# DLRM tower with CIN layers: prologue reordering of gathers, embedding loads and weight staging, and a single-DMA embedding broadcast

A Trainium2 kernel in raw Bass, reviewed for correctness before it was run.

## The reference

~~~python
import numpy as np
import jax
import jax.numpy as jnp
def _softmax(x, axis=-1):
    return jax.nn.softmax(x, axis=axis)
def _gelu(x):
    return jax.nn.gelu(x, approximate=True)
def _silu(x):
    return jax.nn.silu(x)
def _sigmoid(x):
    return jax.nn.sigmoid(x)
def _layernorm(x, axis=-1, eps=1e-05):
    m = jnp.mean(x, axis=axis, keepdims=True)
    v = jnp.var(x, axis=axis, keepdims=True)
    return (x - m) / jnp.sqrt(v + eps)
def _scatter_add(tgt, idx, src, axis=0):
    return tgt.at[idx].add(src)
def _segment_sum(src, seg, n):
    return jax.ops.segment_sum(src, seg, n)
kernel_name = 'mk_dlrm_tower_d1_rec_r8_1a0ced'
def setup_inputs(seed: int=0):
    np.random.seed(seed)
    _w = jnp.asarray
    def _rec_inputs():
        import jax
        import jax.numpy as jnp
        _tk = jax.random.key(seed)
        dense_ctx = jax.random.normal(jax.random.fold_in(_tk, 190), (512, 16), jnp.float32)
        ids = jnp.stack([jax.random.randint(jax.random.fold_in(_tk, 200 + f), (512,), 0, v, jnp.int32) for f, v in enumerate([125000, 1250, 12500, 1000, 1250, 1000, 1000, 1000, 1250, 125000, 1250, 1250, 1000, 1250, 125000, 12500, 125000, 125000, 1250, 1000, 1250, 12500, 12500, 12500, 1250, 1250, 1000, 12500, 1000, 1250, 125000, 125000, 1250, 1000, 1250, 1250, 1250, 1000, 1250, 1250])], axis=1)
        tbl_0 = 0.05 * jax.random.normal(jax.random.fold_in(_tk, 500 + 0), (125000, 32), jnp.float32)
        tbl_1 = 0.05 * jax.random.normal(jax.random.fold_in(_tk, 500 + 1), (1250, 32), jnp.float32)
        tbl_2 = 0.05 * jax.random.normal(jax.random.fold_in(_tk, 500 + 2), (12500, 32), jnp.float32)
        tbl_3 = 0.05 * jax.random.normal(jax.random.fold_in(_tk, 500 + 3), (1000, 32), jnp.float32)
        tbl_4 = 0.05 * jax.random.normal(jax.random.fold_in(_tk, 500 + 4), (1250, 32), jnp.float32)
        tbl_5 = 0.05 * jax.random.normal(jax.random.fold_in(_tk, 500 + 5), (1000, 32), jnp.float32)
        tbl_6 = 0.05 * jax.random.normal(jax.random.fold_in(_tk, 500 + 6), (1000, 32), jnp.float32)
        tbl_7 = 0.05 * jax.random.normal(jax.random.fold_in(_tk, 500 + 7), (1000, 32), jnp.float32)
        tbl_8 = 0.05 * jax.random.normal(jax.random.fold_in(_tk, 500 + 8), (1250, 32), jnp.float32)
        tbl_9 = 0.05 * jax.random.normal(jax.random.fold_in(_tk, 500 + 9), (125000, 32), jnp.float32)
        tbl_10 = 0.05 * jax.random.normal(jax.random.fold_in(_tk, 500 + 10), (1250, 32), jnp.float32)
        tbl_11 = 0.05 * jax.random.normal(jax.random.fold_in(_tk, 500 + 11), (1250, 32), jnp.float32)
        tbl_12 = 0.05 * jax.random.normal(jax.random.fold_in(_tk, 500 + 12), (1000, 32), jnp.float32)
        tbl_13 = 0.05 * jax.random.normal(jax.random.fold_in(_tk, 500 + 13), (1250, 32), jnp.float32)
        tbl_14 = 0.05 * jax.random.normal(jax.random.fold_in(_tk, 500 + 14), (125000, 32), jnp.float32)
        tbl_15 = 0.05 * jax.random.normal(jax.random.fold_in(_tk, 500 + 15), (12500, 32), jnp.float32)
        tbl_16 = 0.05 * jax.random.normal(jax.random.fold_in(_tk, 500 + 16), (125000, 32), jnp.float32)
        tbl_17 = 0.05 * jax.random.normal(jax.random.fold_in(_tk, 500 + 17), (125000, 32), jnp.float32)
        tbl_18 = 0.05 * jax.random.normal(jax.random.fold_in(_tk, 500 + 18), (1250, 32), jnp.float32)
        tbl_19 = 0.05 * jax.random.normal(jax.random.fold_in(_tk, 500 + 19), (1000, 32), jnp.float32)
        tbl_20 = 0.05 * jax.random.normal(jax.random.fold_in(_tk, 500 + 20), (1250, 32), jnp.float32)
        tbl_21 = 0.05 * jax.random.normal(jax.random.fold_in(_tk, 500 + 21), (12500, 32), jnp.float32)
        tbl_22 = 0.05 * jax.random.normal(jax.random.fold_in(_tk, 500 + 22), (12500, 32), jnp.float32)
        tbl_23 = 0.05 * jax.random.normal(jax.random.fold_in(_tk, 500 + 23), (12500, 32), jnp.float32)
        tbl_24 = 0.05 * jax.random.normal(jax.random.fold_in(_tk, 500 + 24), (1250, 32), jnp.float32)
        tbl_25 = 0.05 * jax.random.normal(jax.random.fold_in(_tk, 500 + 25), (1250, 32), jnp.float32)
        tbl_26 = 0.05 * jax.random.normal(jax.random.fold_in(_tk, 500 + 26), (1000, 32), jnp.float32)
        tbl_27 = 0.05 * jax.random.normal(jax.random.fold_in(_tk, 500 + 27), (12500, 32), jnp.float32)
        tbl_28 = 0.05 * jax.random.normal(jax.random.fold_in(_tk, 500 + 28), (1000, 32), jnp.float32)
        tbl_29 = 0.05 * jax.random.normal(jax.random.fold_in(_tk, 500 + 29), (1250, 32), jnp.float32)
        tbl_30 = 0.05 * jax.random.normal(jax.random.fold_in(_tk, 500 + 30), (125000, 32), jnp.float32)
        tbl_31 = 0.05 * jax.random.normal(jax.random.fold_in(_tk, 500 + 31), (125000, 32), jnp.float32)
        tbl_32 = 0.05 * jax.random.normal(jax.random.fold_in(_tk, 500 + 32), (1250, 32), jnp.float32)
        tbl_33 = 0.05 * jax.random.normal(jax.random.fold_in(_tk, 500 + 33), (1000, 32), jnp.float32)
        tbl_34 = 0.05 * jax.random.normal(jax.random.fold_in(_tk, 500 + 34), (1250, 32), jnp.float32)
        tbl_35 = 0.05 * jax.random.normal(jax.random.fold_in(_tk, 500 + 35), (1250, 32), jnp.float32)
        tbl_36 = 0.05 * jax.random.normal(jax.random.fold_in(_tk, 500 + 36), (1250, 32), jnp.float32)
        tbl_37 = 0.05 * jax.random.normal(jax.random.fold_in(_tk, 500 + 37), (1000, 32), jnp.float32)
        tbl_38 = 0.05 * jax.random.normal(jax.random.fold_in(_tk, 500 + 38), (1250, 32), jnp.float32)
        tbl_39 = 0.05 * jax.random.normal(jax.random.fold_in(_tk, 500 + 39), (1250, 32), jnp.float32)
        _rk = jax.random.fold_in(_tk, 7)
        W_top1 = 0.049029 * jax.random.normal(jax.random.fold_in(_tk, 801), (416, 512), jnp.float32)
        W_top2 = 0.0441942 * jax.random.normal(jax.random.fold_in(_tk, 802), (512, 256), jnp.float32)
        W_top3 = 0.0625 * jax.random.normal(jax.random.fold_in(_tk, 803), (256, 1), jnp.float32)
        b_top1 = jnp.zeros((512,), jnp.float32)
        b_top2 = jnp.zeros((256,), jnp.float32)
        return (dense_ctx, ids, tbl_0, tbl_1, tbl_2, tbl_3, tbl_4, tbl_5, tbl_6, tbl_7, tbl_8, tbl_9, tbl_10, tbl_11, tbl_12, tbl_13, tbl_14, tbl_15, tbl_16, tbl_17, tbl_18, tbl_19, tbl_20, tbl_21, tbl_22, tbl_23, tbl_24, tbl_25, tbl_26, tbl_27, tbl_28, tbl_29, tbl_30, tbl_31, tbl_32, tbl_33, tbl_34, tbl_35, tbl_36, tbl_37, tbl_38, tbl_39, W_top1, b_top1, W_top2, b_top2, W_top3)
    dense_ctx, ids, tbl_0, tbl_1, tbl_2, tbl_3, tbl_4, tbl_5, tbl_6, tbl_7, tbl_8, tbl_9, tbl_10, tbl_11, tbl_12, tbl_13, tbl_14, tbl_15, tbl_16, tbl_17, tbl_18, tbl_19, tbl_20, tbl_21, tbl_22, tbl_23, tbl_24, tbl_25, tbl_26, tbl_27, tbl_28, tbl_29, tbl_30, tbl_31, tbl_32, tbl_33, tbl_34, tbl_35, tbl_36, tbl_37, tbl_38, tbl_39, W_top1, b_top1, W_top2, b_top2, W_top3 = _rec_inputs()
    def _L0_rec_setup():
        import jax, jax.numpy as jnp
        import numpy as np
        LAYER_SIZES = [200, 200, 200]
        key = jax.random.key(seed)
        ks = jax.random.split(key, 7)
        B, F, D = (256, 40, 32)
        field_nums = [F, 100, 100]
        inp = {'inputs': jax.random.normal(ks[0], (B, F, D), dtype=jnp.float32)}
        for i, size in enumerate(LAYER_SIZES):
            fan_in = field_nums[i] * F
            inp[f'W{i}'] = jax.random.normal(ks[1 + 2 * i], (size, fan_in), dtype=jnp.float32) * (1.0 / np.sqrt(fan_in))
            inp[f'b{i}'] = jnp.zeros((size,), dtype=jnp.float32)
        return inp
    _L0_rec_all = _L0_rec_setup()
    _L0_rec_in = {k: v for k, v in _L0_rec_all.items() if k in ('W0', 'b0', 'W1', 'b1', 'W2', 'b2')}
    del _L0_rec_all
    return {'dense_ctx': dense_ctx, 'ids': ids, 'tbl_0': tbl_0, 'tbl_1': tbl_1, 'tbl_2': tbl_2, 'tbl_3': tbl_3, 'tbl_4': tbl_4, 'tbl_5': tbl_5, 'tbl_6': tbl_6, 'tbl_7': tbl_7, 'tbl_8': tbl_8, 'tbl_9': tbl_9, 'tbl_10': tbl_10, 'tbl_11': tbl_11, 'tbl_12': tbl_12, 'tbl_13': tbl_13, 'tbl_14': tbl_14, 'tbl_15': tbl_15, 'tbl_16': tbl_16, 'tbl_17': tbl_17, 'tbl_18': tbl_18, 'tbl_19': tbl_19, 'tbl_20': tbl_20, 'tbl_21': tbl_21, 'tbl_22': tbl_22, 'tbl_23': tbl_23, 'tbl_24': tbl_24, 'tbl_25': tbl_25, 'tbl_26': tbl_26, 'tbl_27': tbl_27, 'tbl_28': tbl_28, 'tbl_29': tbl_29, 'tbl_30': tbl_30, 'tbl_31': tbl_31, 'tbl_32': tbl_32, 'tbl_33': tbl_33, 'tbl_34': tbl_34, 'tbl_35': tbl_35, 'tbl_36': tbl_36, 'tbl_37': tbl_37, 'tbl_38': tbl_38, 'tbl_39': tbl_39, 'W_top1': W_top1, 'b_top1': b_top1, 'W_top2': W_top2, 'b_top2': b_top2, 'W_top3': W_top3, 'L0_rec_W0': _L0_rec_in['W0'], 'L0_rec_b0': _L0_rec_in['b0'], 'L0_rec_W1': _L0_rec_in['W1'], 'L0_rec_b1': _L0_rec_in['b1'], 'L0_rec_W2': _L0_rec_in['W2'], 'L0_rec_b2': _L0_rec_in['b2']}
def reference(dense_ctx, ids, tbl_0, tbl_1, tbl_2, tbl_3, tbl_4, tbl_5, tbl_6, tbl_7, tbl_8, tbl_9, tbl_10, tbl_11, tbl_12, tbl_13, tbl_14, tbl_15, tbl_16, tbl_17, tbl_18, tbl_19, tbl_20, tbl_21, tbl_22, tbl_23, tbl_24, tbl_25, tbl_26, tbl_27, tbl_28, tbl_29, tbl_30, tbl_31, tbl_32, tbl_33, tbl_34, tbl_35, tbl_36, tbl_37, tbl_38, tbl_39, W_top1, b_top1, W_top2, b_top2, W_top3, L0_rec_W0, L0_rec_b0, L0_rec_W1, L0_rec_b1, L0_rec_W2, L0_rec_b2):
    import jax
    import jax.numpy as jnp
    def _L0_rec_ref(inputs, W0, b0, W1, b1, W2, b2):
        import jax, jax.numpy as jnp
        import numpy as np
        LAYER_SIZES = [200, 200, 200]
        params = [(W0, b0), (W1, b1), (W2, b2)]
        B, F, D = inputs.shape
        h = inputs
        outs = []
        n_layers = len(params)
        for i, (W, bias) in enumerate(params):
            x = jnp.einsum('bhd,bmd->bhmd', h, inputs).reshape(B, -1, D)
            y = jax.nn.relu(jnp.einsum('oi,bid->bod', W, x) + bias[None, :, None])
            if i != n_layers - 1:
                h, direct = jnp.split(y, 2, axis=1)
            else:
                direct = y
            outs.append(direct)
        result = jnp.concatenate(outs, axis=1)
        return result.sum(-1)
    e = jnp.stack([tbl_0[ids[:, 0]], tbl_1[ids[:, 1]], tbl_2[ids[:, 2]], tbl_3[ids[:, 3]], tbl_4[ids[:, 4]], tbl_5[ids[:, 5]], tbl_6[ids[:, 6]], tbl_7[ids[:, 7]], tbl_8[ids[:, 8]], tbl_9[ids[:, 9]], tbl_10[ids[:, 10]], tbl_11[ids[:, 11]], tbl_12[ids[:, 12]], tbl_13[ids[:, 13]], tbl_14[ids[:, 14]], tbl_15[ids[:, 15]], tbl_16[ids[:, 16]], tbl_17[ids[:, 17]], tbl_18[ids[:, 18]], tbl_19[ids[:, 19]], tbl_20[ids[:, 20]], tbl_21[ids[:, 21]], tbl_22[ids[:, 22]], tbl_23[ids[:, 23]], tbl_24[ids[:, 24]], tbl_25[ids[:, 25]], tbl_26[ids[:, 26]], tbl_27[ids[:, 27]], tbl_28[ids[:, 28]], tbl_29[ids[:, 29]], tbl_30[ids[:, 30]], tbl_31[ids[:, 31]], tbl_32[ids[:, 32]], tbl_33[ids[:, 33]], tbl_34[ids[:, 34]], tbl_35[ids[:, 35]], tbl_36[ids[:, 36]], tbl_37[ids[:, 37]], tbl_38[ids[:, 38]], tbl_39[ids[:, 39]]], axis=1)
    z = _L0_rec_ref(e, L0_rec_W0, L0_rec_b0, L0_rec_W1, L0_rec_b1, L0_rec_W2, L0_rec_b2)
    z = z.reshape(z.shape[0], -1)
    h = jnp.concatenate([z, dense_ctx], axis=1)
    h = jnp.maximum(h @ W_top1 + b_top1, 0.0)
    h = jnp.maximum(h @ W_top2 + b_top2, 0.0)
    y = h @ W_top3
    return y
_drawn_inputs = setup_inputs
def setup_inputs(seed=0):
    import zlib
    import numpy as np
    out = dict(_drawn_inputs(seed))
    spreads = {'b_top1': (0.0, 2.0),
     'b_top2': (0.0, 2.0),
     'L0_rec_b0': (0.0, 0.279),
     'L0_rec_b1': (0.0, 0.589),
     'L0_rec_b2': (0.0, 0.8)}
    factors = {'tbl_0': 8.0,
     'tbl_1': 8.0,
     'tbl_2': 8.0,
     'tbl_3': 8.0,
     'tbl_4': 8.0,
     'tbl_5': 8.0,
     'tbl_6': 8.0,
     'tbl_7': 8.0,
     'tbl_8': 8.0,
     'tbl_9': 8.0,
     'tbl_10': 8.0,
     'tbl_11': 8.0,
     'tbl_12': 8.0,
     'tbl_13': 8.0,
     'tbl_14': 8.0,
     'tbl_15': 8.0,
     'tbl_16': 8.0,
     'tbl_17': 8.0,
     'tbl_18': 8.0,
     'tbl_19': 8.0,
     'tbl_20': 8.0,
     'tbl_21': 8.0,
     'tbl_22': 8.0,
     'tbl_23': 8.0,
     'tbl_24': 8.0,
     'tbl_25': 8.0,
     'tbl_26': 8.0,
     'tbl_27': 8.0,
     'tbl_28': 8.0,
     'tbl_29': 8.0,
     'tbl_30': 8.0,
     'tbl_31': 8.0,
     'tbl_32': 8.0,
     'tbl_33': 8.0,
     'tbl_34': 8.0,
     'tbl_35': 8.0,
     'tbl_36': 8.0,
     'tbl_37': 8.0,
     'tbl_38': 8.0,
     'tbl_39': 8.0,
     'L0_rec_W0': 8.0,
     'L0_rec_W1': 8.0,
     'L0_rec_W2': 6.429,
     'dense_ctx': 8.0}
    for name, (base, spread) in spreads.items():
        noise = np.random.default_rng([zlib.crc32(name.encode()), seed]).standard_normal(out[name].shape)
        drawn = base * np.exp(spread * noise) if base else spread * noise
        out[name] = jnp.asarray(drawn.astype(out[name].dtype))
    for name, factor in factors.items():
        out[name] = (out[name] * factor).astype(out[name].dtype)
    return out
~~~

## The kernel before

This version passed the check below.

~~~python
from contextlib import ExitStack
import numpy as np
import concourse.bass as bass
from concourse import mybir
F32 = mybir.dt.float32
F32R = mybir.dt.float32r
I32 = mybir.dt.int32
ALU = mybir.AluOpType
ACT = mybir.ActivationFunctionType
P = 128
BATCH, FIELDS, DIM, DENSE = 512, 40, 32, 16
BLOCK_B = 16
COLS = BLOCK_B * DIM
BLOCKS = BATCH // BLOCK_B
HALF = 100
MAPS = 2 * HALF
DIST = 3
K0 = DIST * FIELDS
TILES0 = 7
K0_LAST = 2 * FIELDS + FIELDS // 2
PAIRS0 = (TILES0 + 1) // 2
WRAP = FIELDS // 2
ROWS_E = FIELDS + WRAP
GH, GM = 25, 5
K1 = GH * GM
HG, MG = HALF // GH, FIELDS // GM
SPREAD = [(0, 16), (16, GH - 16)]
TILES1 = HG * MG
PAIRS1 = TILES1 // 2
MP = MG // 2
PAIRS = PAIRS0 + 2 * PAIRS1
LEAD = PAIRS0 + PAIRS1
XBUF = 3
SBUFS = 3
assert PAIRS % XBUF == 0 and PAIRS % SBUFS == 0
GF = P // BLOCK_B
GATHERS = FIELDS // GF
WRITES = GATHERS + (WRAP + GF - 1) // GF
CHUNK = 4
CHUNKS = TILES1 // CHUNK
AHEAD = 3
PREP = [(1, _c) for _c in range(AHEAD)]
for _k in range(CHUNKS):
    PREP.append((2, _k))
    if _k + AHEAD < CHUNKS:
        PREP.append((1, _k + AHEAD))
STAGED = 3
ZC = 4
ZROWS = HALF + DENSE // ZC
EARLY = BATCH - BLOCK_B
H1T, H2T = 4, 2
TOP_LOADS = 6
def g1_bank(m):
    return (6, 7, 0, 1)[m]
def g2_bank(m):
    return (6, 7)[m]
OUT_BANK = 0
def build_tower(nc, ids, base, table, w0a, w0b, w1, w2, bias, wt1, bt1, wt2, bt2, wt3, dense, out, scratch):
    with ExitStack() as ctx:
        def sb(name, shape, dt=F32):
            return ctx.enter_context(nc.sbuf_tensor(name, shape, dt))
        def sem(name):
            return ctx.enter_context(nc.semaphore(name))
        wh = [sb("wh0", [P, TILES0, MAPS], F32R), sb("wh1", [P, TILES1, MAPS], F32R), sb("wh2", [P, TILES1, MAPS], F32R)]
        wl = [sb("wl0", [P, TILES0, MAPS], F32R), sb("wl1", [P, TILES1, MAPS], F32R), sb("wl2", [P, TILES1, MAPS], F32R)]
        x = sb("x", [P, XBUF, 2, COLS])
        xh = sb("xh", [P, SBUFS, 2, COLS], F32R)
        xl = sb("xl", [P, SBUFS, 2, COLS], F32R)
        e_rep = sb("e_rep", [P, MG, COLS])
        e_near = sb("e_near", [P, 1, COLS])
        e_far = sb("e_far", [P, TILES0, COLS])
        h_rep = [sb("h_rep1", [P, HG, COLS]), sb("h_rep2", [P, HG, COLS])]
        h = sb("h", [P, COLS])
        z = sb("z", [P, 4, BATCH])
        bias_sb = sb("bias_sb", [HALF, 6])
        ids_sb = sb("ids_sb", [P, BLOCKS * GATHERS], I32)
        base_sb = sb("base_sb", [P, GATHERS], I32)
        idx = sb("idx", [P, GATHERS], I32)
        rows = sb("rows", [P, GATHERS, DIM])
        bt1_sb = sb("bt1_sb", [P, H1T])
        bt2_sb = sb("bt2_sb", [P, H2T])
        wt3_sb = sb("wt3_sb", [P, H2T])
        ps = ctx.enter_context(nc.psum_tensor("ps", [P, 8, COLS], F32))
        w0a_st = h_rep[0][:, :, :].rearrange("p a n -> p (a n)")[:, 0:TILES0 * MAPS].rearrange("p (t o) -> p t o", o=MAPS)
        w0b_st = h_rep[1][:, :, :].rearrange("p a n -> p (a n)")[:, 0:TILES0 * MAPS].rearrange("p (t o) -> p t o", o=MAPS)
        w_st = [room.rearrange("p a n -> p (a n)")[:, 0:CHUNK * MAPS].rearrange("p (t o) -> p t o", o=MAPS)
                for room in (h_rep[1][:, 0:2, :], h_rep[1][:, 2:4, :], z[:, 2:4, :])]
        far = e_far[:, :, :].rearrange("p t n -> p (t n)")
        wt1_sb = far[0:ZROWS, 0:2048].rearrange("p (c n) -> p c n", c=ZC)
        wt2_sb = far[:, 2048:3072].rearrange("p (k n) -> p k n", k=H1T)
        g1 = [h_rep[0][:, m, :] for m in range(H1T)]
        g2 = [far[:, 3072:3584], e_near[:, 0, :]]
        y_sb = h[0:1, :]
        ids_loaded = sem("ids_loaded")
        idx_ready = sem("idx_ready")
        gathered = sem("gathered")
        gathered0 = [sem(f"gathered0_{c}") for c in range(GATHERS)]
        scratch_written = sem("scratch_written")
        scratch0_written = sem("scratch0_written")
        w0_loaded = sem("w0_loaded")
        w0_summed = sem("w0_summed")
        w_loaded = [sem(f"w_loaded{b}") for b in range(STAGED)]
        w_high = sem("w_high")
        w_low = sem("w_low")
        w2_low = sem("w2_low")
        bias_loaded = sem("bias_loaded")
        e0_loaded = [sem(f"e0_loaded{q}") for q in range(PAIRS0)]
        e_loaded = [sem(f"e_loaded{p}") for p in range(MP)]
        h_made = [sem("h_made1"), sem("h_made2")]
        h_loaded = [[sem(f"h_loaded{l}_{g}") for g in range(HG)] for l in (1, 2)]
        x_ready = sem("x_ready")
        xh_ready = sem("xh_ready")
        xl_ready = sem("xl_ready")
        x_used = sem("x_used")
        y_read = sem("y_read")
        top_loaded = sem("top_loaded")
        g1_sum = sem("g1_sum")
        g1_ready = sem("g1_ready")
        g2_sum = sem("g2_sum")
        g2_ready = sem("g2_ready")
        out_sum = sem("out_sum")
        y2_last = sem("y2_last")
        z_last = sem("z_last")
        out_ready = sem("out_ready")
        out_written = sem("out_written")
        def stage_tiles(layer, q):
            if layer == 0:
                return 2 * q, min(2, TILES0 - 2 * q), (K0 if 2 * q + 1 < TILES0 else K0_LAST)
            return 2 * q, 2, K1
        block = ctx.enter_context(nc.Block())
        def w_split(layer, c):
            return (w_low, 2 + c) if layer == 1 else (w2_low, 1 + c)
        def write_rows(eng, b, c, f0, top, written):
            n = min(GF, top - f0)
            eng.dma_start(scratch[bass.ds(b * ROWS_E + f0, n), :].rearrange("f (s d) -> (f s) d", d=DIM),
                          rows[0:n * BLOCK_B, c, :]).then_inc(written, 16)
        @block.gpsimd
        def _(pool):
            pool.wait_ge(ids_loaded, 32)
            target = pool.alloc_register("target")
            def gather(b):
                nc.gpsimd.tensor_tensor(idx[:, :], ids_sb[:, bass.ds(b * GATHERS, GATHERS)], base_sb[:, :],
                                        ALU.add).then_inc(idx_ready, 1)
                pool.reg_mov(target, b + 1)
                pool.wait_ge(ids_loaded, 32)
                pool.wait_ge(idx_ready, target)
                for c in range(GATHERS):
                    landed = gathered0[c] if isinstance(b, int) else gathered
                    pool.indirect_dma_start(rows[:, c, :], None, table,
                                            bass.IndirectOffsetOnAxis(ap=idx[:, c:c + 1], axis=0)).then_inc(landed, 16)
                if not isinstance(b, int):
                    pool.wait_ge(gathered, b * (16 * GATHERS))
                    for c in range(GATHERS):
                        write_rows(pool, b, c, GF * c, FIELDS, scratch_written)
                        if GF * c < WRAP:
                            write_rows(pool, b, c, FIELDS + GF * c, ROWS_E, scratch_written)
                if isinstance(b, int):
                    pool.wait_ge(scratch0_written, 16 * WRITES)
                else:
                    pool.wait_ge(scratch_written, b * (16 * WRITES))
            gather(0)
            for c in range(CHUNKS):
                n = PREP.index((2, c))
                pool.wait_ge(w_high, n + 2)
                nc.gpsimd.tensor_tensor(wl[2][0:K1, c * CHUNK:(c + 1) * CHUNK, :], w_st[n % STAGED][0:K1],
                                        wh[2][0:K1, c * CHUNK:(c + 1) * CHUNK, :].bitcast(F32),
                                        ALU.subtract).then_inc(w2_low, 1)
            with pool.Fori(1, BLOCKS) as b:
                gather(b)
        @block.sync
        def _(sp):
            target = sp.alloc_register("target")
            def after(signal, count):
                if not isinstance(count, int):
                    sp.reg_mov(target, count)
                    count = target
                sp.wait_ge(bias_loaded, 16)
                sp.wait_ge(signal, count)
            def load_e0(b):
                if isinstance(b, int) and b == 0:
                    sp.wait_ge(scratch0_written, 16 * WRITES)
                else:
                    after(scratch_written, b * (16 * WRITES))
                for kk in range(DIST):
                    sp.dma_start(e_near[kk * FIELDS:(kk + 1) * FIELDS, 0, :],
                                 scratch[bass.ds(b * ROWS_E, FIELDS), :]).then_inc(e0_loaded[0], 16)
                for q in range(PAIRS0):
                    t, tiles, _ = stage_tiles(0, q)
                    for kk in range(DIST):
                        first = scratch[bass.ds(b * ROWS_E + (DIST * t + kk), FIELDS), :]
                        sp.dma_start(e_far[kk * FIELDS:(kk + 1) * FIELDS, t:t + tiles, :],
                                     bass.AP(first.tensor, first.offset, [[COLS, FIELDS], [DIST * COLS, tiles], [1, COLS]]))\
                          .then_inc(e0_loaded[q], 16)
            def load_e(b, p):
                for a in range(2):
                    j = 2 * p + a
                    for h0, hn in SPREAD:
                        sp.dma_start(e_rep[GM * h0:GM * (h0 + hn), j, :],
                                     scratch[bass.ds(b * ROWS_E + GM * j, GM), :].unsqueeze(0)
                                     .broadcast_to([hn, GM, COLS])).then_inc(e_loaded[p], 16)
            def load_h(layer, count):
                after(h_made[layer - 1], count)
                for g in range(HG):
                    for h0, hn in SPREAD:
                        sp.dma_start(h_rep[layer - 1][GM * h0:GM * (h0 + hn), g, :],
                                     h[GH * g + h0:GH * g + h0 + hn, :].unsqueeze(1)
                                     .broadcast_to([hn, GM, COLS])).then_inc(h_loaded[layer - 1][g], 16)
            sp.dma_start(w0a_st, w0a).then_inc(w0_loaded, 16)
            sp.dma_start(w0b_st, w0b).then_inc(w0_loaded, 16)
            sp.dma_start(bias_sb[:, :], bias).then_inc(bias_loaded, 16)
            for c in range(GATHERS):
                sp.wait_ge(gathered0[c], 16)
                write_rows(sp, 0, c, GF * c, FIELDS, scratch0_written)
            load_e0(0)
            for p in range(MP):
                load_e(0, p)
            def load_w(n):
                layer, c = PREP[n]
                if n < 2:
                    sp.wait_ge(w0_summed, 1)
                elif n >= STAGED:
                    sp.wait_ge(*w_split(*PREP[n - STAGED]))
                sp.dma_start(w_st[n % STAGED], (w1, w2)[layer - 1][:, c * CHUNK:(c + 1) * CHUNK, :]).then_inc(w_loaded[n % STAGED], 16)
            for n in range(STAGED):
                load_w(n)
            load_h(1, 1)
            for n in range(STAGED, len(PREP)):
                load_w(n)
            sp.wait_ge(x_ready, PAIRS0)
            load_e0(1)
            sp.wait_ge(*w_split(1, CHUNKS - 1))
            sp.wait_ge(*w_split(2, CHUNKS - 1))
            sp.dma_start(z[HALF:ZROWS, :, :], dense.rearrange("(p c) b -> p c b", c=ZC)).then_inc(top_loaded, 16)
            sp.dma_start(bt1_sb[:, :], bt1).then_inc(top_loaded, 16)
            sp.dma_start(bt2_sb[:, :], bt2).then_inc(top_loaded, 16)
            sp.dma_start(wt3_sb[:, :], wt3).then_inc(top_loaded, 16)
            def turn(i, last):
                at = i * PAIRS + LEAD
                after(x_ready, i * PAIRS + PAIRS0)
                load_h(2, i + 1)
                after(x_ready, at + PAIRS0)
                load_h(1, i + 2)
                if not last:
                    load_e0(i + 2)
                else:
                    sp.dma_start(wt1_sb, wt1).then_inc(top_loaded, 16)
                    sp.dma_start(wt2_sb, wt2.rearrange("(k p) n -> p k n", k=H1T)).then_inc(top_loaded, 16)
                for p in range(MP):
                    after(x_ready, at + (PAIRS0 + HG * (p + 1)))
                    load_e(i + 1, p)
            with sp.Fori(0, BLOCKS - 2) as i:
                turn(i, False)
            turn(BLOCKS - 2, True)
            sp.wait_ge(x_ready, PAIRS * (BLOCKS - 1) + PAIRS0)
            load_h(2, BLOCKS)
            sp.wait_ge(out_ready, 2)
            sp.dma_start(out, y_sb).then_inc(out_written, 16)
            sp.wait_ge(out_written, 16)
        @block.vector
        def _(dve):
            def multiply(layer, q, turn, s, b):
                t, tiles, k = stage_tiles(layer, q)
                n = turn * PAIRS + s
                if not isinstance(n, int) or n >= XBUF:
                    dve.wait_ge(xl_ready, n - (XBUF - 1))
                o = x[0:k, s % XBUF, 0:tiles, :]
                if layer == 0:
                    dve.wait_ge(e0_loaded[q], (b + 1) * (16 * DIST * (2 if q == 0 else 1)))
                    near = e_near[0:k, 0:1, :].broadcast_to([k, tiles, COLS])
                    far_ = e_far[0:k, t:t + tiles, :]
                    nc.vector.tensor_tensor(o, near, far_, ALU.mult).then_inc(x_ready, 1)
                    return
                p, g = q // HG, q % HG
                if p == 0:
                    dve.wait_ge(h_loaded[layer - 1][g], (b + 1) * (16 * len(SPREAD)))
                if g == 0 and layer == 1:
                    dve.wait_ge(e_loaded[p], (b + 1) * (2 * 16 * len(SPREAD)))
                nc.vector.tensor_tensor(o, h_rep[layer - 1][0:k, g:g + 1, :].broadcast_to([k, tiles, COLS]),
                                        e_rep[0:k, 2 * p:2 * p + 2, :], ALU.mult).then_inc(x_ready, 1)
            def low_part(layer, q, turn, s):
                t, tiles, k = stage_tiles(layer, q)
                n = turn * PAIRS + s
                dve.wait_ge(xh_ready, n + 1)
                if not isinstance(n, int) or n >= SBUFS:
                    dve.wait_ge(x_used, n - (SBUFS - 1))
                nc.vector.tensor_tensor(xl[0:k, s % SBUFS, 0:tiles, :], x[0:k, s % XBUF, 0:tiles, :],
                                        xh[0:k, s % SBUFS, 0:tiles, :].bitcast(F32), ALU.subtract).then_inc(xl_ready, 1)
            def w_low_part(c):
                if c < 0:
                    src, layer, t, tiles, k = w0a_st, 0, 0, TILES0, K0
                    dve.wait_ge(w_high, 1)
                else:
                    n = PREP.index((1, c))
                    src, layer, t, tiles, k = w_st[n % STAGED], 1, c * CHUNK, CHUNK, K1
                    dve.wait_ge(w_high, n + 2)
                nc.vector.tensor_tensor(wl[layer][0:k, t:t + tiles, :], src[0:k],
                                        wh[layer][0:k, t:t + tiles, :].bitcast(F32), ALU.subtract).then_inc(w_low, 1)
            dve.wait_ge(w0_loaded, 32)
            nc.vector.tensor_tensor(w0a_st[0:K0], w0a_st[0:K0], w0b_st[0:K0], ALU.add).then_inc(w0_summed, 1)
            w_low_part(-1)
            for q in range(PAIRS0):
                multiply(0, q, 0, q, 0)
                if q:
                    low_part(0, q - 1, 0, q - 1)
            low_part(0, PAIRS0 - 1, 0, PAIRS0 - 1)
            for c in range(AHEAD):
                w_low_part(c)
            for q in range(PAIRS1):
                multiply(1, q, 0, PAIRS0 + q, 0)
                if q:
                    low_part(1, q - 1, 0, PAIRS0 + q - 1)
                if q % 2 and q // 2 + AHEAD < CHUNKS:
                    w_low_part(q // 2 + AHEAD)
            ORDER = [(0, q, 1) for q in range(PAIRS0)] + [(2, q, 0) for q in range(PAIRS1)] + [(1, q, 1) for q in range(PAIRS1)]
            with dve.Fori(0, BLOCKS - 1) as i:
                for s, (layer, q, ahead) in enumerate(ORDER):
                    multiply(layer, q, i, LEAD + s, i + ahead)
                    before = ORDER[s - 1]
                    low_part(before[0], before[1], i, LEAD + s - 1)
            low_part(1, PAIRS1 - 1, BLOCKS - 1, LEAD - 1)
            for q in range(PAIRS1):
                multiply(2, q, BLOCKS - 1, LEAD + q, BLOCKS - 1)
                if q:
                    low_part(2, q - 1, BLOCKS - 1, LEAD + q - 1)
            low_part(2, PAIRS1 - 1, BLOCKS - 1, LEAD + PAIRS1 - 1)
            for part in range(2):
                dve.wait_ge(y2_last, part + 1)
                nc.vector.tensor_reduce(z[0:HALF, 2 + part, EARLY:BATCH],
                                        x[0:HALF, part, 0, :].rearrange("p (s d) -> p s d", d=DIM),
                                        mybir.AxisListType.X, ALU.add).then_inc(z_last, 1)
        @block.scalar
        def _(act):
            def high_part(layer, q, turn, s):
                t, tiles, k = stage_tiles(layer, q)
                n = turn * PAIRS + s
                act.wait_ge(x_ready, n + 1)
                if not isinstance(n, int) or n >= SBUFS:
                    act.wait_ge(x_used, n - (SBUFS - 1))
                nc.scalar.activation(xh[0:k, s % SBUFS, 0:tiles, :], x[0:k, s % XBUF, 0:tiles, :],
                                     ACT.Copy).then_inc(xh_ready, 1)
            def w_high_part(n):
                if n == 0:
                    src, layer, t, tiles, k = w0a_st, 0, 0, TILES0, K0
                    act.wait_ge(w0_summed, 1)
                else:
                    layer, c = PREP[n - 1]
                    src, t, tiles, k = w_st[(n - 1) % STAGED], c * CHUNK, CHUNK, K1
                    act.wait_ge(w_loaded[(n - 1) % STAGED], 16 * ((n - 1) // STAGED + 1))
                nc.scalar.activation(wh[layer][0:k, t:t + tiles, :], src[0:k], ACT.Copy).then_inc(w_high, 1)
            def hidden(layer, pairs):
                act.wait_ge(x_used, pairs)
                nc.scalar.activation(h[0:HALF, :], ps[0:HALF, 2 * layer, :], ACT.Relu,
                                     bias=bias_sb[:, 2 * layer:2 * layer + 1]).then_inc(h_made[layer], 1)
            def direct(layer, part, b, s, last=False):
                y = ps[0:HALF, 2 * layer + part, s * DIM:(s + 1) * DIM]
                c = layer if layer < 2 else 2 + part
                ins = nc.scalar.activation(y, y, ACT.Relu, bias=bias_sb[:, 2 * layer + part:2 * layer + part + 1],
                                           accum_out=z[0:HALF, c, bass.ds(b * BLOCK_B + s, 1)])
                if last:
                    ins.then_inc(y_read, 1)
            def directs(layer, parts, b):
                jobs = [(layer, part, b, s) for part in parts for s in range(BLOCK_B)]
                return [(*j, n == len(jobs) - 1) for n, j in enumerate(jobs)]
            act.dma_start(ids_sb[:, :], ids).then_inc(ids_loaded, 16)
            act.dma_start(base_sb[:, :], base).then_inc(ids_loaded, 16)
            w_high_part(0)
            for c in range(GATHERS):
                if GF * c < WRAP:
                    act.wait_ge(gathered0[c], 16)
                    write_rows(act, 0, c, FIELDS + GF * c, ROWS_E, scratch0_written)
            act.wait_ge(bias_loaded, 16)
            for q in range(PAIRS0):
                high_part(0, q, 0, q)
            for n in range(AHEAD):
                w_high_part(n + 1)
            hidden(0, PAIRS0)
            todo = directs(0, [1], 0)
            prepared = AHEAD + 1
            w_high_part(prepared)
            prepared += 1
            for q in range(PAIRS1):
                high_part(1, q, 0, PAIRS0 + q)
                if q % 2:
                    for _ in range(2):
                        if prepared <= len(PREP):
                            w_high_part(prepared)
                            prepared += 1
                direct(*todo.pop(0))
            def turn(i):
                ORDER = [(0, q) for q in range(PAIRS0)] + [(2, q) for q in range(PAIRS1)] + [(1, q) for q in range(PAIRS1)]
                todo = []
                for s, (layer, q) in enumerate(ORDER):
                    high_part(layer, q, i, LEAD + s)
                    if s == SBUFS - 1:
                        hidden(1, i * PAIRS + LEAD)
                        todo += directs(1, [1], i)
                    elif s == PAIRS0 + HG - 1:
                        hidden(0, i * PAIRS + (LEAD + PAIRS0))
                        todo += directs(0, [1], i + 1)
                    elif s == PAIRS0 + PAIRS1 + SBUFS - 1:
                        act.wait_ge(x_used, i * PAIRS + (LEAD + PAIRS0 + PAIRS1))
                        todo += directs(2, [0, 1], i)
                    else:
                        for _ in range(3):
                            if todo:
                                direct(*todo.pop(0))
                while todo:
                    direct(*todo.pop(0))
            with act.Fori(0, BLOCKS - 1) as i:
                turn(i)
            def hidden_top1(n, lo, hi):
                for m in range(H1T):
                    act.wait_ge(g1_sum, n * H1T + m + 1)
                    nc.scalar.activation(g1[m][:, lo:hi], ps[:, g1_bank(m), lo:hi], ACT.Relu,
                                         bias=bt1_sb[:, m:m + 1]).then_inc(g1_ready, 1)
            def hidden_top2(n, lo, hi):
                for m in range(H2T):
                    act.wait_ge(g2_sum, n * H2T + m + 1)
                    nc.scalar.activation(g2[m][:, lo:hi], ps[:, g2_bank(m), lo:hi], ACT.Relu,
                                         bias=bt2_sb[:, m:m + 1]).then_inc(g2_ready, 1)
            def output(n, lo, hi):
                act.wait_ge(out_sum, n + 1)
                nc.scalar.activation(y_sb[:, lo:hi], ps[0:1, OUT_BANK, lo:hi], ACT.Copy).then_inc(out_ready, 1)
            hidden(1, PAIRS * (BLOCKS - 1) + LEAD)
            hidden_top1(0, 0, EARLY)
            hidden_top2(0, 0, EARLY)
            todo = directs(1, [1], BLOCKS - 1)
            for q in range(PAIRS1):
                high_part(2, q, BLOCKS - 1, LEAD + q)
                if q == HG - 1:
                    output(0, 0, EARLY)
                if q >= HG:
                    for _ in range(2):
                        if todo:
                            direct(*todo.pop(0))
            for part in range(2):
                act.wait_ge(x_used, PAIRS * BLOCKS)
                nc.scalar.activation(x[0:HALF, part, 0, :], ps[0:HALF, 4 + part, :], ACT.Relu,
                                     bias=bias_sb[:, 4 + part:5 + part]).then_inc(y2_last, 1)
            hidden_top1(1, EARLY, BATCH)
            hidden_top2(1, EARLY, BATCH)
            output(1, EARLY, BATCH)
        @block.tensor
        def _(pe):
            def contract(layer, q, turn, at):
                n, s = turn * PAIRS + at, at % SBUFS
                t0, tiles, k_ = stage_tiles(layer, q)
                total = TILES0 if layer == 0 else TILES1
                def mm(half, w, xs, a, start, stop):
                    t = t0 + a
                    return nc.tensor.matmul(ps[0:HALF, 2 * layer + half, :], w[layer][0:k_, t, half * HALF:(half + 1) * HALF],
                                            xs[0:k_, s, a, :], start=start, stop=stop)
                pe.wait_ge(xh_ready, n + 1)
                for a in range(tiles):
                    for half in range(2):
                        mm(half, wh, xh, a, t0 + a == 0, False)
                        mm(half, wl, xh, a, False, False)
                pe.wait_ge(xl_ready, n + 1)
                for a in range(tiles):
                    for half in range(2):
                        last = mm(half, wh, xl, a, False, t0 + a == total - 1)
                last.then_inc(x_used, 1)
            pe.wait_ge(w_low, 1)
            for q in range(PAIRS0):
                contract(0, q, 0, q)
            for q in range(PAIRS1):
                if q % 2 == 0:
                    pe.wait_ge(*w_split(1, q // 2))
                contract(1, q, 0, PAIRS0 + q)
            pe.wait_ge(*w_split(2, CHUNKS - 1))
            with pe.Fori(0, BLOCKS - 1) as i:
                pe.wait_ge(y_read, i * 3 + 1)
                for q in range(PAIRS0):
                    contract(0, q, i, LEAD + q)
                for q in range(PAIRS1):
                    contract(2, q, i, LEAD + PAIRS0 + q)
                pe.wait_ge(y_read, i * 3 + 2)
                for q in range(PAIRS1):
                    contract(1, q, i, LEAD + PAIRS0 + PAIRS1 + q)
            def tower(n, lo, hi):
                for m in range(H1T):
                    for c in range(ZC):
                        last = nc.tensor.matmul(ps[:, g1_bank(m), lo:hi], wt1_sb[:, c, m * P:(m + 1) * P],
                                                z[0:ZROWS, c, lo:hi], start=(c == 0), stop=(c == ZC - 1))
                    last.then_inc(g1_sum, 1)
                for m in range(H2T):
                    for k in range(H1T):
                        if m == 0:
                            pe.wait_ge(g1_ready, n * H1T + k + 1)
                        last = nc.tensor.matmul(ps[:, g2_bank(m), lo:hi], wt2_sb[:, k, m * P:(m + 1) * P],
                                                g1[k][:, lo:hi], start=(k == 0), stop=(k == H1T - 1))
                    last.then_inc(g2_sum, 1)
                for k in range(H2T):
                    pe.wait_ge(g2_ready, n * H2T + k + 1)
                    last = nc.tensor.matmul(ps[0:1, OUT_BANK, lo:hi], wt3_sb[:, k:k + 1], g2[k][:, lo:hi],
                                            start=(k == 0), stop=(k == H2T - 1))
                last.then_inc(out_sum, 1)
            pe.wait_ge(top_loaded, 16 * TOP_LOADS)
            pe.wait_ge(y_read, 3 * (BLOCKS - 1) + 1)
            pe.wait_ge(x_ready, PAIRS * (BLOCKS - 1) + LEAD)
            tower(0, 0, EARLY)
            for q in range(PAIRS1):
                contract(2, q, BLOCKS - 1, LEAD + q)
            pe.wait_ge(z_last, 2)
            pe.wait_ge(y_read, 3 * (BLOCKS - 1) + 2)
            tower(1, EARLY, BATCH)
def kernel(**inputs):
    import concourse.bacc as bacc
    from concourse.bass_utils import run_bass_kernel_spmd
    tables = [np.asarray(inputs[f"tbl_{f}"]) for f in range(FIELDS)]
    starts = np.concatenate([[0], np.cumsum([t.shape[0] for t in tables])[:-1]]).astype(np.int32)
    def lane(a, rows=P):
        return np.concatenate([a, np.zeros((rows - a.shape[0], *a.shape[1:]), a.dtype)]) if a.shape[0] < rows else a
    def cin_weights(w):
        w = np.asarray(w).reshape(MAPS, HG, GH, MP, 2, GM)
        return lane(np.ascontiguousarray(w.transpose(2, 5, 3, 1, 4, 0)).reshape(K1, TILES1, MAPS))
    w0 = np.asarray(inputs["L0_rec_W0"]).reshape(MAPS, FIELDS, FIELDS)
    near = np.zeros((DIST, FIELDS, TILES0, MAPS), w0.dtype)
    far = np.zeros((DIST, FIELDS, TILES0, MAPS), w0.dtype)
    for k in range(FIELDS // 2 + 1):
        for hh in range(FIELDS if k < FIELDS // 2 else FIELDS // 2):
            m = (hh + k) % FIELDS
            near[k % DIST, hh, k // DIST] = w0[:, hh, m]
            if k:
                far[k % DIST, hh, k // DIST] = w0[:, m, hh]
    def cols(v, n):
        return np.ascontiguousarray(np.asarray(v).reshape(n, -1).T)
    arrays = {
        "ids": np.ascontiguousarray(np.asarray(inputs["ids"]).reshape(BLOCKS, BLOCK_B, GATHERS, GF).transpose(3, 1, 0, 2)
                                    .reshape(P, BLOCKS * GATHERS)),
        "base": np.ascontiguousarray(np.repeat(starts.reshape(GATHERS, GF).T, BLOCK_B, axis=0)),
        "table": np.concatenate(tables),
        "w0a": lane(near.reshape(K0, TILES0, MAPS)),
        "w0b": lane(far.reshape(K0, TILES0, MAPS)),
        "w1": cin_weights(inputs["L0_rec_W1"]),
        "w2": cin_weights(inputs["L0_rec_W2"]),
        "bias": np.concatenate([cols(inputs[f"L0_rec_b{n}"], 2) for n in range(3)], axis=1),
        "wt1": np.ascontiguousarray(np.concatenate([
            np.asarray(inputs["W_top1"])[:ZC * HALF].reshape(ZC, HALF, -1).transpose(1, 0, 2),
            np.asarray(inputs["W_top1"])[ZC * HALF:].reshape(DENSE // ZC, ZC, -1)])),
        "bt1": cols(inputs["b_top1"], H1T),
        "wt2": np.asarray(inputs["W_top2"]),
        "bt2": cols(inputs["b_top2"], H2T),
        "wt3": cols(inputs["W_top3"], H2T),
        "dense": np.ascontiguousarray(np.asarray(inputs["dense_ctx"]).T),
    }
    nc = bacc.Bacc("TRN2", target_bir_lowering=False, num_devices=1)
    args = {k: nc.dram_tensor(f"in_{k}", a.shape, mybir.dt.from_np(a.dtype), kind="ExternalInput").ap()
            for k, a in arrays.items()}
    args["out"] = nc.dram_tensor("out_y", (1, BATCH), F32, kind="ExternalOutput").ap()
    args["scratch"] = nc.dram_tensor("scratch_e", (BLOCKS * ROWS_E, COLS), F32, kind="Internal").ap()
    build_tower(nc, **args)
    r = run_bass_kernel_spmd(nc, [{f"in_{k}": a for k, a in arrays.items()}], core_ids=[0])
    return r.results[0]["out_y"].reshape(BATCH, 1)
~~~

## The change

The change shortens the start of the kernel. Block 1's table gather moves ahead of the Pool engine's share of the weight splitting, so block 1's embeddings can be loaded while weights are still being staged. Block 0's `e_rep` loads are spread between the weight chunk loads, each issued shortly before the multiplies that need it. Each `e_rep` tile is now filled by one broadcast DMA over 125 partitions instead of two, and the matching wait count is halved.

~~~diff
--- before.py
+++ after.py
@@ -137,36 +137,37 @@
         @block.gpsimd
         def _(pool):
             pool.wait_ge(ids_loaded, 32)
             target = pool.alloc_register("target")
-            def gather(b):
+            def gather(b, first=False):
                 nc.gpsimd.tensor_tensor(idx[:, :], ids_sb[:, bass.ds(b * GATHERS, GATHERS)], base_sb[:, :],
                                         ALU.add).then_inc(idx_ready, 1)
                 pool.reg_mov(target, b + 1)
                 pool.wait_ge(ids_loaded, 32)
                 pool.wait_ge(idx_ready, target)
                 for c in range(GATHERS):
-                    landed = gathered0[c] if isinstance(b, int) else gathered
+                    landed = gathered0[c] if first else gathered
                     pool.indirect_dma_start(rows[:, c, :], None, table,
                                             bass.IndirectOffsetOnAxis(ap=idx[:, c:c + 1], axis=0)).then_inc(landed, 16)
-                if not isinstance(b, int):
+                if not first:
                     pool.wait_ge(gathered, b * (16 * GATHERS))
                     for c in range(GATHERS):
                         write_rows(pool, b, c, GF * c, FIELDS, scratch_written)
                         if GF * c < WRAP:
                             write_rows(pool, b, c, FIELDS + GF * c, ROWS_E, scratch_written)
-                if isinstance(b, int):
+                if first:
                     pool.wait_ge(scratch0_written, 16 * WRITES)
                 else:
                     pool.wait_ge(scratch_written, b * (16 * WRITES))
-            gather(0)
+            gather(0, first=True)
+            gather(1)
             for c in range(CHUNKS):
                 n = PREP.index((2, c))
                 pool.wait_ge(w_high, n + 2)
                 nc.gpsimd.tensor_tensor(wl[2][0:K1, c * CHUNK:(c + 1) * CHUNK, :], w_st[n % STAGED][0:K1],
                                         wh[2][0:K1, c * CHUNK:(c + 1) * CHUNK, :].bitcast(F32),
                                         ALU.subtract).then_inc(w2_low, 1)
-            with pool.Fori(1, BLOCKS) as b:
+            with pool.Fori(2, BLOCKS) as b:
                 gather(b)
         @block.sync
         def _(sp):
             target = sp.alloc_register("target")
@@ -193,12 +194,10 @@
                           .then_inc(e0_loaded[q], 16)
             def load_e(b, p):
                 for a in range(2):
                     j = 2 * p + a
-                    for h0, hn in SPREAD:
-                        sp.dma_start(e_rep[GM * h0:GM * (h0 + hn), j, :],
-                                     scratch[bass.ds(b * ROWS_E + GM * j, GM), :].unsqueeze(0)
-                                     .broadcast_to([hn, GM, COLS])).then_inc(e_loaded[p], 16)
+                    sp.dma_start(e_rep[0:K1, j, :], scratch[bass.ds(b * ROWS_E + GM * j, GM), :].unsqueeze(0)
+                                 .broadcast_to([GH, GM, COLS])).then_inc(e_loaded[p], 16)
             def load_h(layer, count):
                 after(h_made[layer - 1], count)
                 for g in range(HG):
                     for h0, hn in SPREAD:
@@ -211,24 +210,26 @@
             for c in range(GATHERS):
                 sp.wait_ge(gathered0[c], 16)
                 write_rows(sp, 0, c, GF * c, FIELDS, scratch0_written)
             load_e0(0)
-            for p in range(MP):
-                load_e(0, p)
             def load_w(n):
                 layer, c = PREP[n]
                 if n < 2:
                     sp.wait_ge(w0_summed, 1)
                 elif n >= STAGED:
                     sp.wait_ge(*w_split(*PREP[n - STAGED]))
                 sp.dma_start(w_st[n % STAGED], (w1, w2)[layer - 1][:, c * CHUNK:(c + 1) * CHUNK, :]).then_inc(w_loaded[n % STAGED], 16)
+            load_e(0, 0)
             for n in range(STAGED):
                 load_w(n)
             load_h(1, 1)
             for n in range(STAGED, len(PREP)):
+                if n % 3 == 1 and n // 3 < MP:
+                    load_e(0, n // 3)
                 load_w(n)
-            sp.wait_ge(x_ready, PAIRS0)
-            load_e0(1)
+                if n == len(PREP) - 3:
+                    sp.wait_ge(x_ready, PAIRS0)
+                    load_e0(1)
             sp.wait_ge(*w_split(1, CHUNKS - 1))
             sp.wait_ge(*w_split(2, CHUNKS - 1))
             sp.dma_start(z[HALF:ZROWS, :, :], dense.rearrange("(p c) b -> p c b", c=ZC)).then_inc(top_loaded, 16)
             sp.dma_start(bt1_sb[:, :], bt1).then_inc(top_loaded, 16)
@@ -273,9 +274,9 @@
                 p, g = q // HG, q % HG
                 if p == 0:
                     dve.wait_ge(h_loaded[layer - 1][g], (b + 1) * (16 * len(SPREAD)))
                 if g == 0 and layer == 1:
-                    dve.wait_ge(e_loaded[p], (b + 1) * (2 * 16 * len(SPREAD)))
+                    dve.wait_ge(e_loaded[p], (b + 1) * (2 * 16))
                 nc.vector.tensor_tensor(o, h_rep[layer - 1][0:k, g:g + 1, :].broadcast_to([k, tiles, COLS]),
                                         e_rep[0:k, 2 * p:2 * p + 2, :], ALU.mult).then_inc(x_ready, 1)
             def low_part(layer, q, turn, s):
                 t, tiles, k = stage_tiles(layer, q)
~~~

## The check

The check is the build for the chip, then a run in the instruction-level simulator with its race detector on. The run must end, and the outputs must be finite and agree with the reference within bounds. The ways it can end:

A. it passes
B. a data race: two accesses to the same memory (SBUF, PSUM or DRAM) that nothing orders, a PSUM bank conflict among them
C. a semaphore race: a wait that different increments can meet, or an increment or clear that is not ordered with a wait and can change what the wait sees
D. deadlock or hang: instructions wait on each other for ever, whether the build finds the cycle, the simulator stops, or the run times out
E. NaN or inf turns up in an output or on the way
F. wrong values: finite, but they differ from the reference by more than the check allows
G. a read of memory that was never written or still holds another tile's data, or an access out of bounds
H. the build refuses the kernel: no space, an operand or instruction that the hardware rules do not allow, or a check of the builder such as low-precision accumulation
I. the chip stops the program with an error

## The review, before the run

**Deadlock in the SP prologue (highest risk).** SP runs in order and now mixes three kinds of wait. `PREP` has 16 entries. `n % 3 == 1 and n // 3 < MP` holds at n = 4, 7, 10, which loads p = 1, 2, 3; p = 0 is loaded earlier, so all four `e_rep` pairs are covered.
- p = 1 (needed by layer-1 q = 4) follows `load_w(3)`, which waits `w_low` ≥ 2. DVE makes that before any layer-1 multiply.
- p = 2 (needed at q = 8) follows `load_w(6)`, which waits `w2_low` ≥ 1. Pool needs `w_high` ≥ 5, and ACT issues that part before `high_part(1, 0)`.
- p = 3 (needed at q = 12) follows `load_w(9)`, which waits `w_low` ≥ 6. DVE gives that at q = 3, after ACT's part 7, which needs only `load_w(6)`.
- `load_w(13)` waits `w_low` ≥ 8, made by DVE at q = 7. `load_w(14)` waits `w2_low` ≥ 5, which needs ACT part 12 at q = 7 and `load_w(11)`. `load_w(15)` waits `w_low` ≥ 9, made at q = 9. DVE needs only p ≤ 2 for these.

No cycle exists.

**`load_e0(1)` inside the loop.** After n = 13, SP waits `scratch_written` ≥ 128 before it stages chunks 14 and 15, which Pool needs. With the old Pool order this would have closed a cycle. `gather(1)` now runs before Pool's chunk loop, and it depends only on `scratch0_written`, supplied by earlier SP and ACT code. The cycle is open.

**Pool gather.** `first` replaces the type test, so `gather(1)` with an integer block takes the `gathered` / `scratch_written` branch. Its waits are 1·80 and 1·128: five gathers, and 5 + 3 row writes of 16 each. The loop continues from b = 2 with 160 and 256. `idx_ready` is awaited at 2, then 3 and up, with one increment per gather. No block is skipped or repeated.

**Reuse of `rows` and `idx`.** `gather(0)` ends with `scratch0_written` ≥ 128. Those writes were issued only after their `gathered0[c]` waits, so both the gathers' reads of `idx` and the writers' reads of `rows` are over before `gather(1)`. `gather(1)` waits for its own gathers and writes before b = 2.

**Scratch.** Block 1 writes rows 60–119. The delayed block 0 loads read rows 0–59, the highest being 18 + 2 + 39 = 59. These ranges are disjoint, and SP has already passed the `scratch0_written` wait in `load_e0(0)`.

**`e_near` / `e_far` overwritten earlier.** `sp.wait_ge(x_ready, PAIRS0)` still precedes `load_e0(1)`. DVE's first four `x_ready` increments are exactly block 0's layer-0 reads. Neither tensor holds staged weights; those lie in `h_rep` and `z`. The same wait also keeps block 1's increments of `e0_loaded` behind block 0's waits.

**`e_loaded` counts.** Two DMAs of 16 per pair and block give 32, against `(b + 1) * (2 * 16)`. The only waiter is `multiply`. `turn` loads block i+1 only after block i's layer-2 readers of that pair. `h_loaded` keeps both `SPREAD` pieces and its old count.

**Broadcast shape.** The destination is 125 × 512 and the source 25 × 5 × 512 with step 0 in front. Row r gets field 5j + r mod 5, as the two pieces gave before. The 16 × 5 and 9 × 5 forms were accepted, and the form is otherwise unchanged. By the Trainium skill's page "DMA: Bandwidth & Descriptors", 125 and 25 allow only five engines, but the completion still totals 16. That affects speed only.

**Unwritten memory and numerics.** Partitions 0–124 of all eight `e_rep` tiles are filled, and readers use `0:k` with k = 125. Arithmetic, PSUM groups and the final tower are untouched. Staging rooms keep their `w_split` waits.

**Least trusted place:** the `load_e0(1)` wait between weight chunks 13 and 14, which is sound only because of Pool's new order.

Chances: A 93%, B 2%, C 1%, D 2%, E 0.3%, F 0.7%, G 0.4%, H 0.5%, I 0.1%.

Forecast: A.

## The result

The version passed the check.

## An earlier try

An earlier version of this change deadlocked:

~~~text
DeadlockException: Deadlock detected!
simulate(): machine quiescent with 46 timeline(s) still parked — deadlock:
  core 0 I-1169: parked on SemWait { wait: SyncWait { sync_type: semaphore, id: 114, ant_name: Some("w_loaded2"), wait_mode: sem_ge_imm, wait_value: Some(80), wait_reg: None }, receive_overhead_ns: 8 }
  core 0 I-1171: parked on DeviceAcquire { device: Engine { engine: Activation, component: WAIT_STAGE }, role: OTHER, parts: DeviceParts { mask: 65535, mode: 0 } }
  core 0 I-1172: parked on DeviceAcquire { device: Engine { engine: Activation, component: WAIT_STAGE }, role: OTHER, parts: DeviceParts { mask: 65535, mode: 0 } }
  core 0 I-1174: parked on DeviceAcquire { device: Engine { engine: Activation, component: WAIT_STAGE }, role: OTHER, parts: DeviceParts { mask: 65535, mode: 0 } }
  core 0 I-2168: parked on DeviceAcquire { device: Engine { engine: PE, component: WAIT_STAGE }, role: OTHER, parts: DeviceParts { mask: 65535, mode: 0 } }
  core 0 I-2168: parked on SemWait { wait: SyncWait { sync_type: semaphore, id: 138, ant_name: Some("xh_ready"), wait_mode: sem_ge_imm, wait_value: Some(17), wait_reg: None }, receive_overhead_ns: 29 }
[cut]
~~~

From that version to this one:

~~~diff
--- before.py
+++ after.py
@@ -138,34 +138,35 @@
         def _(pool):
             pool.wait_ge(ids_loaded, 32)
             target = pool.alloc_register("target")
-            def gather(b):
+            def gather(b, first=False):
                 nc.gpsimd.tensor_tensor(idx[:, :], ids_sb[:, bass.ds(b * GATHERS, GATHERS)], base_sb[:, :],
                                         ALU.add).then_inc(idx_ready, 1)
                 pool.reg_mov(target, b + 1)
                 pool.wait_ge(ids_loaded, 32)
                 pool.wait_ge(idx_ready, target)
                 for c in range(GATHERS):
-                    landed = gathered0[c] if isinstance(b, int) else gathered
+                    landed = gathered0[c] if first else gathered
                     pool.indirect_dma_start(rows[:, c, :], None, table,
                                             bass.IndirectOffsetOnAxis(ap=idx[:, c:c + 1], axis=0)).then_inc(landed, 16)
-                if not isinstance(b, int):
+                if not first:
                     pool.wait_ge(gathered, b * (16 * GATHERS))
                     for c in range(GATHERS):
                         write_rows(pool, b, c, GF * c, FIELDS, scratch_written)
                         if GF * c < WRAP:
                             write_rows(pool, b, c, FIELDS + GF * c, ROWS_E, scratch_written)
-                if isinstance(b, int):
+                if first:
                     pool.wait_ge(scratch0_written, 16 * WRITES)
                 else:
                     pool.wait_ge(scratch_written, b * (16 * WRITES))
-            gather(0)
+            gather(0, first=True)
+            gather(1)
             for c in range(CHUNKS):
                 n = PREP.index((2, c))
                 pool.wait_ge(w_high, n + 2)
                 nc.gpsimd.tensor_tensor(wl[2][0:K1, c * CHUNK:(c + 1) * CHUNK, :], w_st[n % STAGED][0:K1],
                                         wh[2][0:K1, c * CHUNK:(c + 1) * CHUNK, :].bitcast(F32),
                                         ALU.subtract).then_inc(w2_low, 1)
-            with pool.Fori(1, BLOCKS) as b:
+            with pool.Fori(2, BLOCKS) as b:
                 gather(b)
         @block.sync
         def _(sp):
~~~

## Which parts matter

Each of these was run through the same check:

- the change without its part at lines 197 to 200 (from `for h0, hn in SPREAD:`) of the kernel before: failed with a semaphore race ("SemaphoreRace: DVE (I-644) waits for semaphore $123 e_loaded0 >= 32, which can be met by SP (I-246) (incremented it to 32) and also by SP (I-248) (incremented it to 64): on hardware the wait may pass after either.")
- the change without its part at lines 228 to 277 (from `load_w(n)`) of the kernel before: deadlocked ("DeadlockException: Deadlock detected! / simulate(): machine quiescent with 48 timeline(s) still parked — deadlock: /   core 0 I-105: parked on SemWait { wait: SyncWait { sync_type: semaphore, id: 115, ant_name: Some("w_high"), wait_mode: sem_ge_imm, wait_value: Some(7), wait_reg: None }, receive_overhead_ns: 35 }")

## Why

**Early `load_e0(1)` on SP.** This place decided the outcome. In code order SP issues `load_w(13)`, then at `if n == len(PREP) - 3:` runs `load_e0(1)`, which waits `scratch_written` ≥ 1·128, and only then issues `load_w(14)` and `load_w(15)`. Block 1's `scratch_written` increments come from Pool's gather of block 1.

The earlier try differed from this version only in the Pool block. There Pool ran `gather(0)`, then the chunk loop, then `pool.Fori(1, BLOCKS)`. Pool's chunk 6 is `PREP[14]` and waits `w_high` ≥ 16. ACT raises `w_high` to 16 with `w_high_part(15)`, which waits `w_loaded[2]` ≥ 16·(14 // 3 + 1) = 80. Only `load_w(14)` supplies that, and SP places it after `load_e0(1)`. So SP waited for Pool's block 1 gather, Pool for ACT, and ACT for SP's next load.

The printed stop agrees: `w_loaded2` with value 80 is parked. ACT takes parts 15 and 16 after q = 11, when `xh_ready` is 4 + 12 = 16, and PE is parked on 17. The Pool and SP lines are not among those printed; their places follow from the code.

In this version `gather(1)` stands before the chunk loop. It needs its own gathers and row writes, and the earlier `scratch0_written` wait, which depends on none of chunks 14 and 15.

**Integer block number on the counted path.** The `first` flag replaces the type test, so `gather(1)` uses `gathered` ≥ 80 and `scratch_written` ≥ 128. The loop then starts at 2 with 160 and 256. With the old type test, `gather(1)` would have taken the block 0 path and made no row writes. With `Fori(1, BLOCKS)` kept, the repeated trip would have found both counts already met. Neither slip was run.

**One broadcast per `e_rep` tile.** `load_e` now adds 2·16 = 32 per pair and block, and DVE waits `(b + 1) * (2 * 16)`. The two edits belong together. Without the one in `load_e`, each pair gets four DMAs, 64 in all, and the wait for `e_loaded0` ≥ 32 was reported as a semaphore race: increments to 32 and to 64 could both meet it.

**Interleaved `load_e(0, p)`.** The test `n % 3 == 1 and n // 3 < MP` selects n = 4, 7 and 10 for p = 1, 2 and 3, with p = 0 issued earlier. Without the part at lines 228 to 277 the kernel deadlocked. That part holds the in-loop loads, the move of `load_e0(1)` and the new wait value. Without it the wait stays at 64 while block 0 adds 32 to `e_loaded[0]`, so DVE stops at its first layer-1 multiply. The printed `w_high` ≥ 7 belongs to Pool's chunk 1 (`PREP[5]`); ACT reaches that count only after q = 1.

There are limits on where these loads may stand. `load_w(15)` waits `w_low` ≥ 9, which DVE makes at q = 9, after q = 8 needs p = 2. `load_e(0, 2)` placed after it would therefore hang. That is not run.

**Reuse of buffers.** `sp.wait_ge(x_ready, PAIRS0)` still precedes `load_e0(1)`, so block 0's four layer-0 multiplies have read `e_near` and `e_far`. Pool's wait on `scratch0_written` ≥ 128 covers the reuse of `rows` and `idx` by `gather(1)`. The race detector reported nothing on either.

**Not settled.** The lines 228 to 277 run removes three edits at once, so it does not show what each does alone. Apart from the kernel before, which issues them all ahead of the weight loads, no passing run shows other positions of the block 0 `load_e` loads, and no timing is shown.

## On a chip

The simulator pass says nothing of whether the prologue is faster on a chip. By the Trainium skill's page "DMA: Bandwidth & Descriptors", outer sizes 125 and 25 put the single broadcast on 5 engines, where the two pieces (80 with 16, and 45 with 9) could use 16 and 9; no measurement of this kernel is shown.

## The review in hindsight

The forecast was right. The deciding step was "With the old Pool order this would have closed a cycle", followed by the finding that `gather(1)` depends only on `scratch0_written`. The earlier try is exactly that old Pool order with the rest of the change, and it deadlocked with ACT waiting for the load that SP holds behind `load_e0(1)`. The place named as least trusted is the place that had failed.

The count of `e_loaded`, "Two DMAs of 16 per pair and block give 32", is also borne out: the run with the old `load_e` and the new wait was a semaphore race.

One small flaw lies under Scratch. It says the "delayed block 0 loads read rows 0–59", but the delayed ones are the `load_e(0, p)` loads, which reach row 39 at most. Rows up to 59 belong to `load_e0(0)`, which did not move in SP's order. The ranges remain disjoint either way.

## What to carry to other kernels

When a wait moves earlier in an in-order engine's stream, list what that engine issues after it, and check that the producer of the awaited count needs none of it. Here one wait placed before two weight loads deadlocked until the producer's work also moved forward. When the number of DMAs behind a semaphore changes, change the wait in the same step: a wait below the total was a semaphore race. When loads are spread out, check that every one is still issued before its first waiter can block the loop that issues it.
